# Filler matmuls on the tensor engine during start-up, with the miscellaneous PSUM rotation cut from four banks to three

A Trainium2 kernel in raw Bass, reviewed for correctness before it was run.

## The reference

~~~python
import numpy as np
import jax
import jax.numpy as jnp
def _softmax(x, axis=-1):
    return jax.nn.softmax(x, axis=axis)
def _gelu(x):
    return jax.nn.gelu(x, approximate=True)
def _silu(x):
    return jax.nn.silu(x)
def _sigmoid(x):
    return jax.nn.sigmoid(x)
def _layernorm(x, axis=-1, eps=1e-05):
    m = jnp.mean(x, axis=axis, keepdims=True)
    v = jnp.var(x, axis=axis, keepdims=True)
    return (x - m) / jnp.sqrt(v + eps)
def _scatter_add(tgt, idx, src, axis=0):
    return tgt.at[idx].add(src)
def _segment_sum(src, seg, n):
    return jax.ops.segment_sum(src, seg, n)
kernel_name = 'mk_conv_preact_d2_conv_nchw64_r2_44e20b'
def setup_inputs(seed: int=0):
    np.random.seed(seed)
    _w = jnp.asarray
    def _rec_inputs():
        import jax
        import jax.numpy as jnp
        _gk = jax.random.key(seed)
        x = -0.0009438 + 1 * jax.random.normal(jax.random.fold_in(_gk, 1), (2, 32, 48, 48), jnp.float32)
        return x
    x = _rec_inputs()
    def _L0_conv_setup():
        import jax, jax.numpy as jnp
        from jax import lax
        import numpy as np
        KSIZE = 3
        SCALE = 2
        SOFTMAX_SCALE = 10.0
        EPS = 0.0001
        def prelu(x, a):
            return jnp.where(x >= 0, x, a * x)
        def conv1x1(x, W, b):
            return jnp.einsum('bchw,oc->bohw', x, W) + b[None, :, None, None]
        def extract_patches(x, k, s):
            B, C, H, W = x.shape
            Ho, Wo = (-(-H // s), -(-W // s))
            ph = max(0, (Ho - 1) * s + k - H)
            pw = max(0, (Wo - 1) * s + k - W)
            xp = jnp.pad(x, ((0, 0), (0, 0), (ph // 2, ph - ph // 2), (pw // 2, pw - pw // 2)))
            sl = [xp[:, :, i:i + s * (Ho - 1) + 1:s, j:j + s * (Wo - 1) + 1:s] for i in range(k) for j in range(k)]
            p = jnp.stack(sl, axis=2).reshape(B, C, k, k, Ho, Wo)
            return p.transpose(0, 4, 5, 1, 2, 3).reshape(B, Ho * Wo, C, k, k)
        key = jax.random.key(seed)
        ks = jax.random.split(key, 8)
        B, C, H, W = (2, 32, 48, 48)
        Cr = C // 2
        return {'x': jax.random.normal(ks[0], (B, C, H, W), jnp.float32), 'W1': jax.random.normal(ks[1], (Cr, C), jnp.float32) * 0.1, 'b1': jnp.zeros((Cr,), jnp.float32), 'a1': jnp.full((1,), 0.25, jnp.float32), 'W2': jax.random.normal(ks[2], (Cr, C), jnp.float32) * 0.1, 'b2': jnp.zeros((Cr,), jnp.float32), 'a2': jnp.full((1,), 0.25, jnp.float32), 'Wa': jax.random.normal(ks[3], (C, C), jnp.float32) * 0.1, 'ba': jnp.zeros((C,), jnp.float32), 'aa': jnp.full((1,), 0.25, jnp.float32), 'Wd': jax.random.normal(ks[4], (C, C, 3, 3), jnp.float32) * 0.05, 'bd': jnp.zeros((C,), jnp.float32)}
    _L0_conv_all = _L0_conv_setup()
    _L0_conv_in = {k: v for k, v in _L0_conv_all.items() if k in ('W1', 'b1', 'a1', 'W2', 'b2', 'a2', 'Wa', 'ba', 'aa', 'Wd', 'bd')}
    del _L0_conv_all
    def _L1_conv_setup():
        import jax, jax.numpy as jnp
        import numpy as np
        def _dct2_matrix(n: int) -> jnp.ndarray:
            k = np.arange(n)[:, None].astype(np.float64)
            m = np.arange(n)[None, :].astype(np.float64)
            d = np.cos(np.pi * (2.0 * m + 1.0) * k / (2.0 * n))
            scale = np.full((n, 1), np.sqrt(2.0 / n))
            scale[0, 0] = np.sqrt(1.0 / n)
            return jnp.asarray((scale * d).astype(np.float32))
        key = jax.random.key(seed)
        x = jax.random.normal(key, (32, 32, 112, 112), dtype=jnp.float32)
        return {'x': x}
    _L1_conv_all = _L1_conv_setup()
    _L1_conv_in = {k: v for k, v in _L1_conv_all.items() if k in ()}
    del _L1_conv_all
    return {'x': x, 'L0_conv_W1': _L0_conv_in['W1'], 'L0_conv_b1': _L0_conv_in['b1'], 'L0_conv_a1': _L0_conv_in['a1'], 'L0_conv_W2': _L0_conv_in['W2'], 'L0_conv_b2': _L0_conv_in['b2'], 'L0_conv_a2': _L0_conv_in['a2'], 'L0_conv_Wa': _L0_conv_in['Wa'], 'L0_conv_ba': _L0_conv_in['ba'], 'L0_conv_aa': _L0_conv_in['aa'], 'L0_conv_Wd': _L0_conv_in['Wd'], 'L0_conv_bd': _L0_conv_in['bd']}
def reference(x, L0_conv_W1, L0_conv_b1, L0_conv_a1, L0_conv_W2, L0_conv_b2, L0_conv_a2, L0_conv_Wa, L0_conv_ba, L0_conv_aa, L0_conv_Wd, L0_conv_bd):
    import jax
    import jax.numpy as jnp
    def _L0_conv_ref(x, W1, b1, a1, W2, b2, a2, Wa, ba, aa, Wd, bd):
        import jax, jax.numpy as jnp
        from jax import lax
        import numpy as np
        KSIZE = 3
        SCALE = 2
        SOFTMAX_SCALE = 10.0
        EPS = 0.0001
        def prelu(x, a):
            return jnp.where(x >= 0, x, a * x)
        def conv1x1(x, W, b):
            return jnp.einsum('bchw,oc->bohw', x, W) + b[None, :, None, None]
        def extract_patches(x, k, s):
            B, C, H, W = x.shape
            Ho, Wo = (-(-H // s), -(-W // s))
            ph = max(0, (Ho - 1) * s + k - H)
            pw = max(0, (Wo - 1) * s + k - W)
            xp = jnp.pad(x, ((0, 0), (0, 0), (ph // 2, ph - ph // 2), (pw // 2, pw - pw // 2)))
            sl = [xp[:, :, i:i + s * (Ho - 1) + 1:s, j:j + s * (Wo - 1) + 1:s] for i in range(k) for j in range(k)]
            p = jnp.stack(sl, axis=2).reshape(B, C, k, k, Ho, Wo)
            return p.transpose(0, 4, 5, 1, 2, 3).reshape(B, Ho * Wo, C, k, k)
        B, C, H, W = x.shape
        s, k = (SCALE, KSIZE)
        kernel = s * k
        embed_w = prelu(conv1x1(x, Wa, ba), aa)
        match_in = prelu(conv1x1(x, W1, b1), a1)
        raw_w = extract_patches(embed_w, kernel, s)
        ref = x.reshape(B, C, H // s, s, W // s, s).mean(axis=(3, 5))
        ref = prelu(conv1x1(ref, W2, b2), a2)
        w = extract_patches(ref, k, 1)
        norm = jnp.maximum(jnp.sqrt(jnp.sum(w * w, axis=(2, 3, 4), keepdims=True)), EPS)
        wn = (w / norm).reshape(B, -1, C // 2 * k * k)
        xp = extract_patches(match_in, k, 1).reshape(B, -1, C // 2 * k * k)
        yi = jnp.einsum('blc,bqc->blq', wn, xp)
        yi = jax.nn.softmax(yi * SOFTMAX_SCALE, axis=1)
        L = H // s * (W // s)
        yi = yi.reshape(B, L, H, W)
        def tconv(y, wk):
            wf = jnp.flip(wk, axis=(-2, -1)).transpose(1, 0, 2, 3)
            pad = kernel - 1 - s
            return lax.conv_general_dilated(y[None], wf, (1, 1), ((pad, pad), (pad, pad)), lhs_dilation=(s, s), dimension_numbers=('NCHW', 'OIHW', 'NCHW'))[0]
        yt = jax.vmap(tconv)(yi, raw_w)
        yd = lax.conv_general_dilated(yt, Wd, (2, 2), ((1, 1), (1, 1)), dimension_numbers=('NCHW', 'OIHW', 'NCHW'))
        yd = yd + bd[None, :, None, None]
        return (yd / 6.0)[:, :, :H, :W]
    def _L1_conv_ref(x):
        import jax, jax.numpy as jnp
        import numpy as np
        def _dct2_matrix(n: int) -> jnp.ndarray:
            k = np.arange(n)[:, None].astype(np.float64)
            m = np.arange(n)[None, :].astype(np.float64)
            d = np.cos(np.pi * (2.0 * m + 1.0) * k / (2.0 * n))
            scale = np.full((n, 1), np.sqrt(2.0 / n))
            scale[0, 0] = np.sqrt(1.0 / n)
            return jnp.asarray((scale * d).astype(np.float32))
        B, C, H, W = x.shape
        Dh = _dct2_matrix(H)
        Dw = _dct2_matrix(W)
        y = jnp.einsum('kh,bchw->bckw', Dh, x)
        y = jnp.einsum('lw,bckw->bckl', Dw, y)
        return y
    def _gn(v, G=32, eps=1e-05):
        B_, C_, H_, W_ = v.shape
        g = v.reshape(B_, G, C_ // G, H_, W_)
        m = jnp.mean(g, axis=(2, 3, 4), keepdims=True)
        s = jnp.var(g, axis=(2, 3, 4), keepdims=True)
        return ((g - m) / jnp.sqrt(s + eps)).reshape(v.shape)
    def _ln_c(v, eps=1e-06):
        m = jnp.mean(v, axis=1, keepdims=True)
        s = jnp.var(v, axis=1, keepdims=True)
        return (v - m) / jnp.sqrt(s + eps)
    def _ln_t(v, eps=1e-05):
        m = jnp.mean(v, axis=-1, keepdims=True)
        s = jnp.var(v, axis=-1, keepdims=True)
        return (v - m) / jnp.sqrt(s + eps)
    def _to_tokens(v):
        B_, C_, H_, W_ = v.shape
        return v.reshape(B_, C_, H_ * W_).transpose(0, 2, 1)
    def _from_tokens(t, like):
        B_, C_, H_, W_ = like.shape
        return t.transpose(0, 2, 1).reshape(B_, C_, H_, W_)
    x = x + _L0_conv_ref(_gn(x), L0_conv_W1, L0_conv_b1, L0_conv_a1, L0_conv_W2, L0_conv_b2, L0_conv_a2, L0_conv_Wa, L0_conv_ba, L0_conv_aa, L0_conv_Wd, L0_conv_bd)
    x = x + _L1_conv_ref(_gn(x))
    return x
_drawn_inputs = setup_inputs
def setup_inputs(seed=0):
    import zlib
    import numpy as np
    out = dict(_drawn_inputs(seed))
    spreads = {'L0_conv_b1': (0.0, 0.1),
     'L0_conv_b2': (0.0, 0.1),
     'L0_conv_ba': (0.0, 0.1),
     'L0_conv_bd': (0.0, 0.59)}
    factors = {}
    for name, (base, spread) in spreads.items():
        noise = np.random.default_rng([zlib.crc32(name.encode()), seed]).standard_normal(out[name].shape)
        drawn = base * np.exp(spread * noise) if base else spread * noise
        out[name] = jnp.asarray(drawn.astype(out[name].dtype))
    for name, factor in factors.items():
        out[name] = (out[name] * factor).astype(out[name].dtype)
    return out
~~~

## The kernel before

This version passed the check below.

Parts that the change does not touch are left out, as marked.

~~~python
from contextlib import ExitStack
import concourse.bass as bass
import concourse.mybir as mybir
import numpy as np
F32 = mybir.dt.float32
F32R = mybir.dt.float32r
ALU = mybir.AluOpType
ACT = mybir.ActivationFunctionType
AX = mybir.AxisListType
B, C, H, W = 2, 32, 48, 48
CR = C // 2
Q = H * W
HL, WL = H // 2, W // 2
L = HL * WL
HALF = L // 2
ROWS = 8
CHUNK = ROWS * W
NCH = Q // CHUNK
QUARTER = Q // 4
REFQ = L // 4
GN_EPS = 1e-5
NORM_EPS = 1e-4
SOFTMAX_SCALE = 10.0
TPC = 3
JW = W // TPC
NT = B * NCH * TPC
NG = B * NCH
LAG = 3
FILL = TPC * LAG
KP = WL + 1
PT = (HL + 2) * KP + 2
KROWS = 5
KB = 5
KEYS = [KROWS * KP] * 4 + [(HL - 4 * KROWS) * KP]
ZT = [1, 2, 3, 4, 5, 0]
P0, P1, P2, P3, P4, P5, PAIR0 = 0, 3, 6, 9, 12, 15, (18, 21)
DOWN0, UP5 = 24, 27
COLS01 = 30
NTILES = 32
SLOT = [P0, P1, P2, P3, P4, P5]
SUMS = {"pair0": 0, "z1": 3, "pair2": 6, "z2": 7, "z3": 12, "pair4": 15, "z4": 16, "z5": 21, "z0": 24}
SUMS_EVERY = {"pair0": 1, "z1": 1, "pair2": 2, "z2": 2, "z3": 1, "pair4": 2, "z4": 2, "z5": 1, "z0": 1}
NSUMS = 27
NTILE_EDGES = 3
NPOOL_EDGES = NTILE_EDGES
SUMS_FOR = [6, 12, 15, 21, 24, 27]
GP = W + 2
P_W1, P_W2, P_WA, P_WD = 0, 96, 192, 288
P_B1, P_B2, P_BA, P_A1, P_A2, P_AA, P_BD = 576, 577, 578, 579, 580, 581, 582
NP = 584
HALFQ = Q // 2
BLOCKS = NCH + 2
SHIFTS = [(0, 3), (-1, 3), (1, 2)]
IM2COL = len(SHIFTS) + 3
GROUPS = ((0, 1), (1, 1), (2, 2), (4, 2))
GROUP_OF = [n for n, (_, chunks) in enumerate(GROUPS) for _ in range(chunks)]
EMPTIES = {"mean": "dve", "bias_2": "dve", "bias_1": "dve", "bias_a": "dve", "conv2": "dve", "conv1": "dve", "emb": "dve", "ek": "dve", "norm": "dve", "inorm": "dve", "zn": "act", "d1": "dve",
           "d2": "dve"}
BEFORE = [
    ("xs", 0, (0,)), ("mean", 0, (0,)), ("weights", 0, (0,)), ("bias_2", 0, (0,)), ("xs", 1, (0,)), ("conv2", 0, (0, 1)),
    ("squares", 0, (0,)), ("bias_1", 0, (0,)), ("conv1", 0, (0, 1)), ("mean", 1, (0,)), ("conv1", 0, (2, 3, 4, 5)),
    ("norm", 0, (0,)), ("conv1", 0, (6, 7)), ("inorm", 0, (0, 1)),
    ("ninth", 0, (0,)), ("keys", 0, (0, 1)), ("split", 0, (0, 1))]
SPREAD = [
    ("weights", 1, 1, 0, 1), ("bias_2", 1, 1, 1, 1), ("conv2", 1, 2, 2, 1), ("wst", 0, 1, 2, 1), ("bias_1", 1, 1, 4, 1),
    ("bias_a", 0, 1, 5, 1), ("squares", 1, 1, 6, 1), ("emb", 0, 2, 7, 2), ("conv1", 1, 8, 11, 1.5), ("ek", 0, 2, 14, 2),
    ("norm", 1, 1, 25, 1), ("inorm", 1, 2, 30, 2), ("wst", 1, 1, 31, 1), ("keys", 1, 2, 34, 3), ("bias_a", 1, 1, 34, 1),
    ("residual", 0, 1, 36, 1), ("emb", 1, 2, 39, 2), ("ek", 1, 2, 45, 2), ("residual", 1, 1, 60, 1),
    ("stats", 0, 6, 91, 1), ("deviation", 0, 1, 98, 1), ("x1n", 0, 3, 102, 2), ("zn", 0, 3, 108, 1),
    ("d1", 0, 2, 115, 2), ("d2", 0, 2, 121, 2)]
SPLIT_LEAD = 10
BEHIND_PE = {
    "act": {"conv2": 1, "conv1": 1, "emb": 1, "ek": 1, "zn": 1, "d1": 1},
    "dve": {"mean": 2, "bias_2": 2, "bias_1": 2, "bias_a": 2, "conv2": 2, "conv1": 2, "emb": 2, "ek": 2, "norm": 2,
            "inorm": 2, "keys": 1, "split": 1, "d1": 2, "d2": 2},
    "pool": {"mean": 3, "norm": 3, "squares": 1, "deviation": 1}}
def stages(b, *names):
    return [(name, b, i) for name, n in names for i in range(n)]
def side_jobs():
    before = [(name, b, k) for name, b, parts in BEFORE for k in parts]
    starts = [(first + int(k * pace), name, b, k) for name, b, n, first, pace in SPREAD for k in range(n)]
    starts += [(3 * TPC * g - SPLIT_LEAD, "split", g // NCH, g % NCH) for g in range(2, NG)]
    starts.sort(key=lambda job: job[0])
    gaps = {}
    for eng in ("pe", "act", "dve", "pool"):
        gaps[eng] = {}
        for at, name, b, k in starts:
            at += BEHIND_PE.get(eng, {}).get(name, 0)
            gaps[eng].setdefault(divmod(at, 3), []).append((name, b, k))
    behind = stages(1, ("stats", 6), ("deviation", 1), ("x1n", 3), ("zn", 3), ("d1", 2), ("d2", 2))
    return before, gaps, behind
def sums_done(b, name, jb):
    return NSUMS * b + SUMS[name] + SUMS_EVERY[name] * jb + 1
def program(nc, x, params, dct, x1_copy, out):
    before, gaps, behind = side_jobs()
    steps = TPC * (NG + LAG)
    ordered = before + [job for s in range(steps) for n in range(3) for job in gaps["pe"].get((s, n), [])] + behind
    assert all(max(g)[0] < steps for g in gaps.values())
    plan = [job for job in ordered if job[0] in EMPTIES]
    misc_no = {job: n for n, job in enumerate(plan)}
    convs = [job for job in plan if job[0] in ("conv2", "conv1", "emb")]
    nfour = sum(name in EMPTIES for name, _, _ in before)
    nfour += sum(name in EMPTIES for (s, _), jobs in gaps["pe"].items() if s < FILL for name, _, _ in jobs)
    def emptied(n):
        eng = EMPTIES[plan[n][0]]
        return eng, sum(EMPTIES[name] == eng for name, _, _ in plan[:n + 1])
    with ExitStack() as ctx:
        def sb(name, shape, dt=F32):
            return ctx.enter_context(nc.sbuf_tensor(name, shape, dt))
        def pb(name, shape):
            return ctx.enter_context(nc.psum_tensor(name, shape, F32))
        def sem(name):
            return ctx.enter_context(nc.semaphore(name))
        def sems(name, n=B):
            return [sem(f"{name}{i}") for i in range(n)]
        ident = sb("ident", [128, 128])
        ones = sb("ones", [128, 2])
        par = sb("par", [128, NP])
        wba = sb("wba", [128, 4, C])
        wb1 = [sb(f"wb1{b}", [128, 4, 96]) for b in range(B)]
        wb2 = [sb(f"wb2{b}", [128, 4, 96]) for b in range(B)]
        mask = sb("mask", [128, 4])
        smask = sb("smask", [128, 3, 4])
        comb = sb("comb", [128, 4, C])
        comb1 = sb("comb1", [128, C])
        cosm = sb("cosm", [2 * W, 2 * W])
        cosh = sb("cosh", [2 * W, 2 * W], F32R)
        cosl = sb("cosl", [2 * W, 2 * W], F32R)
        bias = sb("bias", [128, B, 3])
        sbias = sb("sbias", [128, B, 3])
# ... lines 131 to 157 left out
        with ExitStack() as over:
            def tmp(name, shape, dt=F32):
                return over.enter_context(nc.sbuf_tensor(name, shape, dt))
# ... lines 161 to 177 left out
        zt = pb("zt", [128, 2, 512])
        yt = pb("yt", [128, 2, 512])
        pm = pb("pm", [128, 2, 512])
        s_par = sem("params_in")
        s_wz = sem("output_weights_zeroed")
# ... lines 183 to 190 left out
        s_out = sem("stored")
        s_const = sem("constants")
        s_tiles = sem("tile_edges_zeroed")
        s_edge = sem("row_before_zeroed")
# ... lines 195 to 224 left out
        s_inv = sems("inverse_norms")
        s_wsc = sems("keys_scaled")
        s_whi = sems("keys_high")
        s_w = sems("keys_ready")
        s_splith = sem("query_high")
        s_split = sem("query_split")
        s_sc = sem("scores")
        s_mx = sem("max")
        s_ex = sem("exp")
        s_rec = sem("inverse_sum")
        s_pn = sem("softmax")
        s_add = sem("row_sums")
        s_pair = sem("column_pairs")
        s_zt = sem("sums_turned")
        s_ys = sem("sums_copied")
        s_mb = sem("taps_block_done")
        s_fin = sem("x1_chunk")
        s_var2 = sems("variance2")
        s_root2 = sems("inverse_root2")
        s_x1out = sems("x1_stored")
        s_xr = sems("residual_in")
        s_nb = sem("negative_constants")
        s_xd = sems("x1_normalised")
        block = ctx.enter_context(nc.Block())
        def F(ap):
            return ap.bitcast(F32)
        def bank(n):
            if n < nfour:
                return (pm[:, 0, :], pm[:, 1, :], yt[:, 0, :], yt[:, 1, :])[n % 4]
            return pm[:, n % 2, :]
        def wait_emptied(eng, name, b, i):
            who, count = emptied(misc_no[name, b, i])
            eng.wait_ge(s_free[who], count)
        def group(eng, name, b, i):
            n = misc_no[name, b, i]
            eng.wait_ge(s_mf, n + 1)
            return bank(n)
        def strided(ap, start, *dims):
            return bass.AP(ap.tensor, ap.offset + start, [list(ap.ap[0])] + [list(d) for d in dims])
        def place_free(eng):
            eng.wait_ge(s_mf, misc_no["ek", B - 1, 1] + 1)
            for n in range(len(GROUPS)):
                eng.wait_ge(s_mim[n], 16 * len(SHIFTS) * B)
            eng.wait_ge(s_nin[1], 48 * B)
            eng.wait_ge(s_wim[B - 1], 16 * IM2COL)
        def perform(jobs, handlers):
            for name, b, i in jobs:
                if name in handlers:
                    handlers[name](b, i)
        def x1(b):
            return v2[64 + C * b:64 + C * (b + 1), :]
        def scores_of(t):
            return zt if t < FILL and t % 2 else ps
        def tile_of(g, jb):
            t = g % NCH
            return SLOT[t] + jb
        def keys_at(tile, row, n, shift=0):
            at = (row + 1) * KP + 1 + shift
            return nt[:, tile, at:at + n]
        def chunk_rows(src, t, col=0, width=W):
            return strided(src, W * t + col, (W * NCH, ROWS), (1, width))
        def by_tile(chunk):
            return strided(chunk, 0, (JW, ROWS), (JW * ROWS, TPC), (1, JW))
        def every_third_column(src, t):
            return strided(src, CHUNK * t, (W, ROWS), (1, TPC), (TPC, JW))
        def turned(bank, rows):
            return strided(bank[0:rows, :], 1, (GP, ROWS), (1, W))
        def turned_thirds(bank, rows, col):
            return strided(bank[0:rows, :], 1 + col, (GP, ROWS), (TPC, JW))
        def sums_at(b, i):
            return ((P0, 0), (P1, -1), (P2, -1), (P3, -1), (P4, -1), (PAIR0[b], 0))[i]
        def load_quarters(eng, b, first, quarters):
            src = x[b].rearrange("c h w -> c (h w)")
# ... lines 298 to 300 left out
        def _(sp):
# ... lines 302 to 312 left out
            def im2col(image, at, row, size, full, last, cols, done):
                pitch = image.shape[1]
                for k, (dx, n) in enumerate(SHIFTS):
                    src = image[32 * k:32 * k + CR, at + dx:at + dx + size]
                    src = bass.AP(src.tensor, src.offset, [[pitch, CR], [row, n], [1, size]])
                    dst = full[3 * CR * k:3 * CR * k + n * CR, cols]
                    sp.dma_start(dst, src).then_inc(done, 16)
# ... lines 320 to 326 left out
            def ref_patches(b):
                sp.wait_ge(s_const, 6)
                sp.wait_ge(s_wimg[b], 1)
                if b:
                    sp.wait_ge(s_w[b - 1], 2)
                im2col(wimg, 1, WL, L, wim, wim8, slice(0, L), s_wim[b])
            def match_patches(b):
                sp.wait_ge(s_const, 6)
                sp.wait_ge(s_mimg[b], 1)
                for n, (t, chunks) in enumerate(GROUPS):
# ... lines 337 to 393 left out
        def _(pool):
            chain = [0]
            def link(ins):
                chain[0] += 1
                ins.then_inc(pool_chain, 1)
                pool.wait_ge(pool_chain, chain[0])
            link(pool.memset(ident[:, :], 0.0))
            pool.affine_select(out=ident[:, :], in_=ident[:, :], compare_op=ALU.not_equal, fill=1.0, base=0,
                               pattern=[[-1, 128]], channel_multiplier=1).then_inc(s_const, 1)
            pool.memset(ones[:, :], 1.0).then_inc(s_const, 1)
            link(pool.memset(mhalf[:, :], -0.5))
            pool.memset(mimg[:, 0:W + 1], 0.0).then_inc(s_const, 1)
            pool.memset(mimg[:, BLOCKS * CHUNK + 1 - W:], 0.0).then_inc(s_const, 1)
            pool.memset(wimg[:, 0:WL + 1], 0.0).then_inc(s_const, 1)
            pool.memset(wimg[:, WL + 1 + L:], 0.0).then_inc(s_const, 1)
            def shifted_tiles(first, count):
                pool.memset(nt[:, first:first + TPC, KP:PT - KP - 2], 0.0).then_inc(s_blank, 1)
                pool.wait_ge(s_blank, count)
            def zeros():
                pool.memset(wdf[:, :], 0.0).then_inc(s_wz, 1)
                pool.wait_ge(s_wz, 1)
            def pooled(b, _):
                pool.wait_ge(s_x4[b], 16 * 4)
                v = x4[b][:, :].rearrange("p (i u j v) -> p i u j v", u=2, j=WL, v=2)
                if b:
                    pool.wait_ge(s_mf, misc_no["conv2", b - 1, 1] + 1)
                link(pool.tensor_tensor(pairs2[:, :].rearrange("p (i u j) -> p i u j", u=2, j=WL), v[:, :, :, :, 0],
                                        v[:, :, :, :, 1], ALU.add))
# ... lines 422 to 425 left out
            def inverse_root(m, half, var_ready, ready):
                pool.wait_ge(var_ready, 1)
                pool.tensor_tensor(m[:, 3:4], m[:, 1:2], half, ALU.pow).then_inc(ready, 1)
                pool.wait_ge(ready, 1)
            def mean(b, _):
                inverse_root(gm[b][:, :], mhalf[:, :], s_var[b], s_root[b])
            def squares(b, _):
                pool.wait_ge(s_const, 6)
                pool.wait_ge(s_wimg[b], 1)
                if b:
# ... lines 436 to 465 left out
            def total(b, name, jb, dst, to, one, row1, other, row2, rows):
# ... lines 467 to 471 left out
                pool.wait_ge(s_add, sums_done(b, name, jb))
            def shifted_sum(done, count, dst, to, one, row1, other, row2):
                pool.tensor_tensor(keys_at(dst, to, KP * HL, -1), keys_at(one, row1, KP * HL, -1),
                                   keys_at(other, row2, KP * HL, 0), ALU.add).then_inc(done, 1)
                pool.wait_ge(done, count)
            def column_pair(b, i):
                k = NCH * b + i
# ... lines 479 to 492 left out
            def row_sums(g, jb):
                b, t = g // NCH, g % NCH
                if t == 0:
                    return
                pool.wait_ge(s_pn, TPC * g + jb + 1)
                if t == 1:
# ... lines 499 to 512 left out
                    total(b, "pair4", jb, P4 + jb, -1, P4 + jb, -1, P5 + jb, 0, HL + 1)
                    total(b, "z4", jb, P3 + jb, -1, P4 + jb, 0, P3 + jb, -1, HL)
                if t >= 2 and jb == 1:
                    column_pair(b, t - 2)
            def deviation(b, i):
                rows = slice(64 + C * b, 64 + C * (b + 1))
                inverse_root(mv2[rows, :], mhalf[rows, :], s_var2[b], s_root2[b])
            handlers = {"xs": pooled, "mean": mean, "squares": squares, "norm": inverse_norms,
                        "deviation": deviation}
            zeros()
            perform(before, handlers)
            shifted_tiles(DOWN0, 1)
            output_weights()
            pool.wait_ge(s_wd, 9)
            shifted_tiles(UP5, 2)
            for s in range(steps):
                if s < NT:
                    row_sums(s // TPC, s % TPC)
                if s >= TPC * NCH and s // TPC % NCH == 0:
                    wrapped_sums(s // TPC // NCH - 1, s % TPC)
                for n in range(3):
                    perform(gaps["pool"].get((s, n), []), handlers)
            perform(behind, handlers)
        @block.tensor
        def _(pe):
            def misc(name, b, i):
                n = misc_no[name, b, i]
                if n < nfour:
                    if n >= 4:
                        wait_emptied(pe, *plan[n - 4])
                else:
                    wait_emptied(pe, *plan[max(n - 2, nfour - 1)])
                return bank(n)
            def mean(b, _):
                pe.wait_ge(s_stat[b], 1)
                if b == 0:
                    pe.wait_ge(s_comb, 1)
                o = misc("mean", b, 0)
                nc.tensor.matmul(o[:, 0:2], comb[:, :, :].rearrange("p q c -> p (q c)"), mv[:, :], start=True,
                                 stop=True).then_inc(s_mf, 1)
            def bias_2(b, _):
                pe.wait_ge(s_wb2[b], 1)
                o = misc("bias_2", b, 0)
                nc.tensor.matmul(o[0:96, 0:1], wb2[b][:, 0, :], gm[b][:, 2:3], start=True, stop=True).then_inc(s_mf, 1)
            def bias_1(b, _):
                pe.wait_ge(s_wb1[b], 1)
                o = misc("bias_1", b, 0)
                nc.tensor.matmul(o[0:96, 0:1], wb1[b][0:C, 0, :], gm[b][0:C, 0:1], start=True, stop=True).then_inc(s_mf, 1)
            def bias_a(b, _):
                pe.wait_ge(s_wba[b], 1)
                o = misc("bias_a", b, 0)
                nc.tensor.matmul(o[:, 0:1], wba[:, :, :].rearrange("p q c -> p (q c)"), gm[b][:, 0:1], start=True,
                                 stop=True).then_inc(s_mf, 1)
            def conv2(b, i):
                if i == 0:
                    pe.wait_ge(s_wb2[b], 1)
                    pe.wait_ge(s_x2[b], 1)
                o = misc("conv2", b, i)
                for k in range(2):
                    last = nc.tensor.matmul(o[0:96, REFQ * k:REFQ * (k + 1)], wb2[b][:, 2 * i + k, :], x2[:, :],
                                            start=True, stop=True)
                last.then_inc(s_mf, 1)
            def conv1(b, i):
                pe.wait_ge(s_wb1[b], 1)
                pe.wait_ge(s_x4[b], 16 * 4)
                o = misc("conv1", b, i)
                nc.tensor.matmul(o[0:96, 0:HALF], wb1[b][:, i // 2, :], x4[b][:, HALF * (i % 2):HALF * (i % 2 + 1)],
                                 start=True, stop=True).then_inc(s_mf, 1)
            def embed(b, i):
                pe.wait_ge(s_wba[b], 1)
                pe.wait_ge(s_xuv[b], 16 * 4)
                o = misc("emb", b, i)
                nc.tensor.matmul(o[:, 0:HALF], wba[:, :, :].rearrange("p q c -> p (q c)"),
                                 strided(xuv[:, :], HALFQ * i, (2 * W, HL // 2), (2, WL)), start=True,
                                 stop=True).then_inc(s_mf, 1)
            def embed_turned(b, i):
                wait_emptied(pe, "emb", b, 1)
                pe.wait_ge(s_wd, 9)
                o = misc("ek", b, i)
                for k, blk in enumerate(range(4) if i == 0 else range(4, 5)):
                    n, at = KEYS[blk], KROWS * KP * blk
                    last = nc.tensor.matmul(o[0:n, 128 * k:128 * (k + 1)], emb[:, at:at + n], wdf[:, :], start=True,
                                            stop=True)
                last.then_inc(s_mf, 1)
            def norm(b, _):
                pe.wait_ge(s_sv[b], 1)
                pe.wait_ge(s_const, 2)
                o = misc("norm", b, 0)
                for n in range(6):
                    last = nc.tensor.matmul(o[0:96, n:n + 1], sv[:, 96 * n:96 * (n + 1)], ones[0:96, 0:1], start=True,
                                            stop=True)
                last.then_inc(s_mf, 1)
            def inverse_norms(b, i):
                pe.wait_ge(s_inv[b], 1)
                o = misc("inorm", b, i)
                for n in range(3):
                    last = nc.tensor.matmul(o[:, 96 * n:96 * (n + 1)],
                                            nrm[:, 6 + 3 * i + n:7 + 3 * i + n].to_broadcast([96, 128]), ident[0:96, 0:96],
                                            start=True, stop=True)
                last.then_inc(s_mf, 1)
            def scores(t):
# ... lines 614 to 619 left out
                if t > 1:
                    pe.wait_ge(s_ex, t - 1 if t < FILL else t)
                pairs = ((mh, wh), (mh, wl), (ml, wh), (mr, wr))
                for n, (m, w) in enumerate(pairs):
                    for i in range(2):
                        last = nc.tensor.matmul(scores_of(t)[:, i, 0:HALF], m[:, k, cols], w[b][:, HALF * i:HALF * (i + 1)],
                                                start=n == 0, stop=n == 3)
                last.then_inc(s_sc, 1)
            def turn(k, blk):
                b, i = k // NCH, k % NCH
                n, r = KEYS[blk], KROWS * blk
                m = KB * k + blk
                if blk == 0:
                    pe.wait_ge(s_add, NSUMS * b + SUMS_FOR[i])
                    pe.wait_ge(s_pair, k + 1)
                if m >= 2:
                    pe.wait_ge(s_ys, m - 1)
                else:
                    pe.wait_ge(s_ex, FILL)
                z, dr = sums_at(b, i)
                pair = COLS01 + k % 2
                work = [(pair, 0, 0, 0), (pair, 0, 1, -1), (z + 1, dr, 2, -1), (z + 2, dr, 2, 0), (z + 2, dr, 1, 1),
                        (z + 2, dr, 3, -1), (z, dr, -1, 1)]
                for at, (tile, dr, col, shift) in enumerate(work):
                    last = nc.tensor.matmul(turned_thirds(zt[:, m % 2, :], n, col), keys_at(tile, r + dr, n, shift),
                                            ident[:, :], start=at == 0, stop=at == len(work) - 1, is_transpose=True,
                                            skip_group_check=True)
                last.then_inc(s_zt, 1)
            def values(k, blk):
                b, n = k // NCH, KEYS[blk]
                pe.wait_ge(s_ys, KB * k + blk + 1)
                if blk == 0:
                    if k % NCH == 0:
                        wait_emptied(pe, "ek", b, 1)
                    if k == 0:
                        wait_emptied(pe, *plan[nfour - 1])
                    if k >= 2:
                        pe.wait_ge(s_fin, 4 * (k - 1))
                nc.tensor.matmul(yt[:, k % 2, 0:CHUNK], ek[b][0:n, blk, :], ys[0:n, blk, :], start=blk == 0,
                                 stop=blk == KB - 1).then_inc(s_mb, 1)
            def x1_turned(b, i):
                part = slice(64 + C * b, 64 + C * (b + 1))
                pe.wait_ge(s_xd[b], i + 1)
                o = misc("zn", b, i)
                for k in range(16):
                    at = W * (16 * i + k)
                    last = nc.tensor.transpose(o[0:W, C * k:C * (k + 1)], xd[part, at:at + W], ident[part, part])
                last.then_inc(s_mf, 1)
            def cosine_w(b, i):
                pe.wait_ge(s_cos, 16)
                wait_emptied(pe, "zn", b, 2)
                o = misc("d1", b, i)
                for k in range(8):
                    c = 16 * i + 2 * k
                    last = nc.tensor.matmul(o[0:2 * H, W * k:W * (k + 1)], zn[:, c:c + 2, :].rearrange("w c h -> w (c h)"),
                                            cosm[0:W, 0:W], start=True, stop=True)
                last.then_inc(s_mf, 1)
            def cosine_h(b, i):
                pe.wait_ge(s_cosl, 1)
                wait_emptied(pe, "d1", b, i)
                o = misc("d2", b, i)
                cols = slice(CHUNK * i, CHUNK * (i + 1))
                for n, (lhs, rhs) in enumerate(((cosh, d1h), (cosh, d1l), (cosl, d1h))):
                    last = nc.tensor.matmul(o[0:2 * H, 0:CHUNK], lhs[:, :], rhs[:, cols], start=n == 0, stop=n == 2)
                last.then_inc(s_mf, 1)
            handlers = {"mean": mean, "bias_2": bias_2, "bias_1": bias_1, "bias_a": bias_a, "conv2": conv2, "conv1": conv1,
                        "emb": embed, "ek": embed_turned, "norm": norm,
                        "inorm": inverse_norms, "zn": x1_turned, "d1": cosine_w, "d2": cosine_h}
            perform(before, handlers)
            scores(0)
            for s in range(steps):
                k, j = s // TPC - LAG, s % TPC
                if s + 1 < NT:
                    scores(s + 1)
                perform(gaps["pe"].get((s, 0), []), handlers)
                if k >= 0 and j == 0:
                    turn(k, 0)
                    if k:
                        values(k - 1, 4)
                perform(gaps["pe"].get((s, 1), []), handlers)
                if k >= 0 and j == 0:
                    turn(k, 1)
                if k >= 0 and j == 1:
                    values(k, 0)
                    turn(k, 2)
                if k >= 0 and j == 2:
                    values(k, 2)
                    turn(k, 4)
                perform(gaps["pe"].get((s, 2), []), handlers)
                if k >= 0 and j == 1:
                    values(k, 1)
                    turn(k, 3)
                if k >= 0 and j == 2:
                    values(k, 3)
            values(NG - 1, 4)
            perform(behind, handlers)
        @block.scalar
        def _(act):
            def zeros():
                act.wait_ge(s_const, 2)
                def zero(dst, done):
                    shape = list(dst.shape)
                    one = strided(ones[0:shape[0], :], 0, *[(0, n) for n in shape[1:]])
                    nc.scalar.activation(dst, one, ACT.Copy, scale=0.0).then_inc(done, 1)
                zero(nt[:, :, 0:KP], s_tiles)
                zero(nt[:, :, PT - KP - 2:], s_tiles)
                zero(strided(nt[:, 0, :], KP, (PT, DOWN0), (KP, HL)), s_tiles)
                for b in range(B):
                    zero(wr[b][:, :], s_zero)
                zero(mr[:, :, :], s_zero)
            def ninth_taps(b, _):
                act.wait_ge(s_const, 6)
                act.wait_ge(s_mimg[b], 1)
                at = 1 + 2 * CHUNK + SHIFTS[2][0]
# ... lines 734 to 741 left out
            def slant(name, b, i, rows, which):
                o = group(act, name, b, i)
                k = convs.index((name, b, i))
                wait_emptied(act, ("bias_1", "bias_2", "bias_a")[which], b, 0)
                if k >= 2:
                    wait_emptied(act, *convs[k - 2])
# ... lines 748 to 763 left out
            def squares(b, _):
                if b:
                    return
                act.wait_ge(s_const, 6)
                act.wait_ge(s_wimg[b], 1)
                n = L + 2 * WL
# ... lines 770 to 803 left out
            def cosine_w(b, i):
# ... lines 805 to 807 left out
                nc.scalar.activation(d1h[:, CHUNK * i:CHUNK * (i + 1)], o[0:2 * H, 0:CHUNK], ACT.Copy).then_inc(s_d1h, 1)
            handlers = {"ninth": ninth_taps, "residual": residual, "conv2": lambda b, i: slant("conv2", b, i, 96, 1),
                        "conv1": lambda b, i: slant("conv1", b, i, 96, 0),
                        "emb": lambda b, i: slant("emb", b, i, 128, 2),
                        "squares": squares, "keys": keys_high, "split": query_high,
                        "zn": x1_turned, "d1": cosine_w}
            load_quarters(nc.scalar, 0, 2, 2)
# ... lines 815 to 817 left out
            zeros()
            perform(before, handlers)
            exp(0)
            for s in range(steps):
                if s < FILL:
                    softmax(s)
                if s + 1 < NT:
                    exp(s + 1)
                perform(gaps["act"].get((s, 0), []), handlers)
                perform(gaps["act"].get((s, 1), []), handlers)
                if FILL <= s + 1 < NT:
                    softmax(s + 1)
                perform(gaps["act"].get((s, 2), []), handlers)
            perform(behind, handlers)
        @block.vector
        def _(dve):
# ... lines 834 to 844 left out
            def statistics(b, _):
# ... lines 846 to 848 left out
                if b:
                    dve.wait_ge(s_mf, misc_no["mean", b - 1, 0] + 1)
                link(nc.vector.bn_aggr(mv[:, :], bnst[:, :, :]))
                nc.vector.scalar_tensor_tensor(out=mv[:, 1:2], in0=mv[:, 0:1], scalar=mv[:, 0:1], in1=mv[:, 1:2],
                                               op0=ALU.mult, op1=ALU.add).then_inc(s_stat[b], 1)
            def mean(b, _):
                o = group(dve, "mean", b, 0)
                link(nc.vector.tensor_copy(gm[b][:, 0:1], o[:, 0:1]))
                link(nc.vector.scalar_tensor_tensor(out=gm[b][:, 2:3], in0=gm[b][:, 0:1], scalar=gm[b][:, 0:1],
# ... lines 858 to 861 left out
            def constants():
                dve.wait_ge(s_const, 1)
                quarters = strided(ident[:, :], 0, (1, C), (C, 4))
                link(nc.vector.tensor_reduce(comb1[:, :], quarters, AX.X, ALU.add))
                nc.vector.tensor_scalar_mul(comb[:, :, :], strided(comb1[:, :], 0, (0, 4), (1, C)), 0.25).then_inc(s_comb, 1)
                link(nc.vector.tensor_reduce(mask[:, :], ident[:, :].rearrange("p (q c) -> p q c", c=C), AX.X, ALU.add))
                link(nc.vector.memset(emb[:, :], 0.0))
            def slope_signs():
# ... lines 870 to 877 left out
                nc.vector.tensor_scalar_mul(smask[:, 0, :], mask[:, :], sign[:, 0:1]).then_inc(s_smask, 1)
            def weights(b, _):
                if b == 0:
                    slope_signs()
# ... lines 882 to 905 left out
            def prelu(name, b, i, rows, which, dst):
# ... lines 907 to 910 left out
                nc.vector.scalar_tensor_tensor(out=dst, in0=o[0:rows, 0:HALF].rearrange("p (h w) -> p h w", w=w),
                                               scalar=bias[0:rows, b, which:which + 1],
                                               in1=slanted[0:rows, k % 2, :].rearrange("p (h w) -> p h w", w=w),
                                               op0=ALU.add, op1=ALU.max).then_inc(s_free["dve"], 1)
            def ref_image(b, i):
                if b and i == 0:
# ... lines 917 to 919 left out
                at = WL + 1 + HALF * i
                prelu("conv2", b, i, 96, 1, wimg[:, at:at + HALF].rearrange("p (h w) -> p h w", w=WL))
                if i == 1:
                    wait_emptied(dve, "conv2", b, 1)
                    edges(wimg[:, WL:], WL, HL, s_wimg[b])
            def match_image(b, i):
                if i == 0:
                    dve.wait_ge(s_const, 4)
                    if b:
                        for n in range(len(GROUPS)):
# ... lines 930 to 932 left out
                at = CHUNK + 1 + W * i
                prelu("conv1", b, i, 96, 0, strided(mimg[:, :], at, (CHUNK, NCH), (1, W)))
                if i == ROWS - 1:
                    wait_emptied(dve, "conv1", b, i)
                    n, last = CHUNK - W, CHUNK * (BLOCKS - 1)
                    nc.vector.tensor_copy(mimg[:, 1 + W:1 + CHUNK],
# ... lines 939 to 982 left out
            def maximum(t):
                dve.wait_ge(s_sc, t + 1)
                nc.vector.tensor_reduce(negm[:, t % 2:t % 2 + 1], scores_of(t)[:, :, 0:HALF], AX.XY, ALU.max,
                                        negate=True).then_inc(s_mx, 1)
            def inverse_sum(t):
                k = t % 2
# ... lines 989 to 997 left out
            def finish(k, n):
# ... lines 999 to 1006 left out
                image = strided(x1(b), W * (t + si) + sj, (W * NCH, rows), (1, cols))
                tap = strided(yt[C * n:C * (n + 1), k % 2, :], 0, (W, rows), (1, cols))
                nc.vector.scalar_tensor_tensor(out=image, in0=tap, scalar=1.0 / 6.0, in1=image, op0=ALU.mult,
                                               op1=ALU.add).then_inc(s_fin, 1)
                dve.wait_ge(s_fin, 4 * k + n + 1)
            def x1_rows(b):
                return slice(64 + C * b, 64 + C * (b + 1))
            def x1_statistics(b, i):
                row_statistics(x1(b), x1_rows(b), bnst2, (i,))
# ... lines 1016 to 1038 left out
            def result(b, i):
# ... lines 1040 to 1043 left out
                nc.vector.tensor_tensor(res[b][:, cols], o[0:2 * H, 0:CHUNK], xr[b][:, cols],
                                        ALU.add).then_inc(s_free["dve"], 1)
            handlers = {"xs": statistics, "mean": mean, "weights": weights, "wst": embedding_weights,
                        "bias_2": lambda b, i: biases("bias_2", b, 96, 1),
                        "bias_1": lambda b, i: biases("bias_1", b, 96, 0),
                        "bias_a": lambda b, i: biases("bias_a", b, 128, 2),
                        "conv2": ref_image, "conv1": match_image, "emb": embed, "ek": embed_keys, "norm": norms,
# ... lines 1051 to 1090 left out
def kernel(**inputs):
# ... lines 1092 to 1114 left out
    ins = [nc.dram_tensor(n, v.shape, F32, kind="ExternalInput").ap() for n, v in arrays.items()]
    out = nc.dram_tensor("out", (B, C, H, W), F32, kind="ExternalOutput").ap()
    x1_copy = nc.dram_tensor("x1_copy", (B, C, H * W), F32, kind="Internal").ap()
# ... lines 1118 to 1120 left out
~~~

## The change

The tensor engine idles often before the main loop and during its first nine steps, so its clock gate falls back to half rate. The change issues dummy matmuls of `ident` with itself in those gaps, in batches of 8, 20 and 20 before the loop and twice five per step while `s < FILL`. To give them a place to write, `yt[:, 1, :]` leaves the rotation of miscellaneous results, which now cycles through `pm` 0, `pm` 1 and `yt` 0. The waits change from `plan[n - 4]` to `plan[n - 3]` to match.

~~~diff
--- before.py
+++ after.py
@@ -56,20 +56,21 @@
 GROUP_OF = [n for n, (_, chunks) in enumerate(GROUPS) for _ in range(chunks)]
 EMPTIES = {"mean": "dve", "bias_2": "dve", "bias_1": "dve", "bias_a": "dve", "conv2": "dve", "conv1": "dve", "emb": "dve", "ek": "dve", "norm": "dve", "inorm": "dve", "zn": "act", "d1": "dve",
            "d2": "dve"}
 BEFORE = [
-    ("xs", 0, (0,)), ("mean", 0, (0,)), ("weights", 0, (0,)), ("bias_2", 0, (0,)), ("xs", 1, (0,)), ("conv2", 0, (0, 1)),
+    ("xs", 0, (0,)), ("busy", 0, (8,)), ("mean", 0, (0,)), ("busy", 1, (20,)), ("weights", 0, (0,)), ("bias_2", 0, (0,)), ("xs", 1, (0,)), ("conv2", 0, (0, 1)),
     ("squares", 0, (0,)), ("bias_1", 0, (0,)), ("conv1", 0, (0, 1)), ("mean", 1, (0,)), ("conv1", 0, (2, 3, 4, 5)),
     ("norm", 0, (0,)), ("conv1", 0, (6, 7)), ("inorm", 0, (0, 1)),
-    ("ninth", 0, (0,)), ("keys", 0, (0, 1)), ("split", 0, (0, 1))]
+    ("ninth", 0, (0,)), ("busy", 2, (20,)), ("keys", 0, (0, 1)), ("split", 0, (0, 1))]
 SPREAD = [
     ("weights", 1, 1, 0, 1), ("bias_2", 1, 1, 1, 1), ("conv2", 1, 2, 2, 1), ("wst", 0, 1, 2, 1), ("bias_1", 1, 1, 4, 1),
     ("bias_a", 0, 1, 5, 1), ("squares", 1, 1, 6, 1), ("emb", 0, 2, 7, 2), ("conv1", 1, 8, 11, 1.5), ("ek", 0, 2, 14, 2),
     ("norm", 1, 1, 25, 1), ("inorm", 1, 2, 30, 2), ("wst", 1, 1, 31, 1), ("keys", 1, 2, 34, 3), ("bias_a", 1, 1, 34, 1),
     ("residual", 0, 1, 36, 1), ("emb", 1, 2, 39, 2), ("ek", 1, 2, 45, 2), ("residual", 1, 1, 60, 1),
     ("stats", 0, 6, 91, 1), ("deviation", 0, 1, 98, 1), ("x1n", 0, 3, 102, 2), ("zn", 0, 3, 108, 1),
     ("d1", 0, 2, 115, 2), ("d2", 0, 2, 121, 2)]
 SPLIT_LEAD = 10
+IDLE = 5
 BEHIND_PE = {
     "act": {"conv2": 1, "conv1": 1, "emb": 1, "ek": 1, "zn": 1, "d1": 1},
     "dve": {"mean": 2, "bias_2": 2, "bias_1": 2, "bias_a": 2, "conv2": 2, "conv1": 2, "emb": 2, "ek": 2, "norm": 2,
             "inorm": 2, "keys": 1, "split": 1, "d1": 2, "d2": 2},
@@ -98,10 +99,10 @@
     assert all(max(g)[0] < steps for g in gaps.values())
     plan = [job for job in ordered if job[0] in EMPTIES]
     misc_no = {job: n for n, job in enumerate(plan)}
     convs = [job for job in plan if job[0] in ("conv2", "conv1", "emb")]
-    nfour = sum(name in EMPTIES for name, _, _ in before)
-    nfour += sum(name in EMPTIES for (s, _), jobs in gaps["pe"].items() if s < FILL for name, _, _ in jobs)
+    nthree = sum(name in EMPTIES for name, _, _ in before)
+    nthree += sum(name in EMPTIES for (s, _), jobs in gaps["pe"].items() if s < FILL for name, _, _ in jobs)
     def emptied(n):
         eng = EMPTIES[plan[n][0]]
         return eng, sum(EMPTIES[name] == eng for name, _, _ in plan[:n + 1])
     with ExitStack() as ctx:
@@ -248,10 +249,10 @@
         block = ctx.enter_context(nc.Block())
         def F(ap):
             return ap.bitcast(F32)
         def bank(n):
-            if n < nfour:
-                return (pm[:, 0, :], pm[:, 1, :], yt[:, 0, :], yt[:, 1, :])[n % 4]
+            if n < nthree:
+                return (pm[:, 0, :], pm[:, 1, :], yt[:, 0, :])[n % 3]
             return pm[:, n % 2, :]
         def wait_emptied(eng, name, b, i):
             who, count = emptied(misc_no[name, b, i])
             eng.wait_ge(s_free[who], count)
@@ -536,14 +537,18 @@
         @block.tensor
         def _(pe):
             def misc(name, b, i):
                 n = misc_no[name, b, i]
-                if n < nfour:
-                    if n >= 4:
-                        wait_emptied(pe, *plan[n - 4])
+                if n < nthree:
+                    if n >= 3:
+                        wait_emptied(pe, *plan[n - 3])
                 else:
-                    wait_emptied(pe, *plan[max(n - 2, nfour - 1)])
+                    wait_emptied(pe, *plan[max(n - 2, nthree - 1)])
                 return bank(n)
+            def busy(_, count):
+                pe.wait_ge(s_const, 1)
+                for _ in range(count):
+                    nc.tensor.matmul(yt[:, 1, 384:512], ident[:, :], ident[:, :], start=True, stop=True)
             def mean(b, _):
                 pe.wait_ge(s_stat[b], 1)
                 if b == 0:
                     pe.wait_ge(s_comb, 1)
@@ -651,9 +656,9 @@
                 if blk == 0:
                     if k % NCH == 0:
                         wait_emptied(pe, "ek", b, 1)
                     if k == 0:
-                        wait_emptied(pe, *plan[nfour - 1])
+                        wait_emptied(pe, *plan[nthree - 1])
                     if k >= 2:
                         pe.wait_ge(s_fin, 4 * (k - 1))
                 nc.tensor.matmul(yt[:, k % 2, 0:CHUNK], ek[b][0:n, blk, :], ys[0:n, blk, :], start=blk == 0,
                                  stop=blk == KB - 1).then_inc(s_mb, 1)
@@ -681,9 +686,9 @@
                 cols = slice(CHUNK * i, CHUNK * (i + 1))
                 for n, (lhs, rhs) in enumerate(((cosh, d1h), (cosh, d1l), (cosl, d1h))):
                     last = nc.tensor.matmul(o[0:2 * H, 0:CHUNK], lhs[:, :], rhs[:, cols], start=n == 0, stop=n == 2)
                 last.then_inc(s_mf, 1)
-            handlers = {"mean": mean, "bias_2": bias_2, "bias_1": bias_1, "bias_a": bias_a, "conv2": conv2, "conv1": conv1,
+            handlers = {"busy": busy, "mean": mean, "bias_2": bias_2, "bias_1": bias_1, "bias_a": bias_a, "conv2": conv2, "conv1": conv1,
                         "emb": embed, "ek": embed_turned, "norm": norm,
                         "inorm": inverse_norms, "zn": x1_turned, "d1": cosine_w, "d2": cosine_h}
             perform(before, handlers)
             scores(0)
@@ -695,9 +700,13 @@
                 if k >= 0 and j == 0:
                     turn(k, 0)
                     if k:
                         values(k - 1, 4)
+                if s < FILL:
+                    busy(s, IDLE)
                 perform(gaps["pe"].get((s, 1), []), handlers)
+                if s < FILL:
+                    busy(s, IDLE)
                 if k >= 0 and j == 0:
                     turn(k, 1)
                 if k >= 0 and j == 1:
                     values(k, 0)
~~~

## The check

The check is the build for the chip, then a run in the instruction-level simulator with its race detector on. The run must end, and the outputs must be finite and agree with the reference within bounds. The ways it can end:

A. it passes
B. a data race: two accesses to the same memory (SBUF, PSUM or DRAM) that nothing orders, a PSUM bank conflict among them
C. a semaphore race: a wait that different increments can meet, or an increment or clear that is not ordered with a wait and can change what the wait sees
D. deadlock or hang: instructions wait on each other for ever, whether the build finds the cycle, the simulator stops, or the run times out
E. NaN or inf turns up in an output or on the way
F. wrong values: finite, but they differ from the reference by more than the check allows
G. a read of memory that was never written or still holds another tile's data, or an access out of bounds
H. the build refuses the kernel: no space, an operand or instruction that the hardware rules do not allow, or a check of the builder such as low-precision accumulation
I. the chip stops the program with an error

## The review, before the run

**Filler destination.** `busy` writes `yt[:, 1, 384:512]`. After the change `bank(n)` returns only `pm[:, 0]`, `pm[:, 1]` and `yt[:, 0]`, so no misc job and no reader through `group` touches `yt` bank 1.

The next user of that bank is `values(1, 0)`. It runs at step 3·(1+3)+1 = 13, while fillers stop after step 8. Both are on the tensor engine, whose matmuls complete in program order. `values` writes columns 0:384, and `finish` reads at most 8·48 = 384 columns, so filler results are never read.

Each filler has `start=True, stop=True`. The PSUM page of the Trainium skill says a first matmul clears the written-bits of its whole bank. No accumulation group is open in `yt` 1 before step 13, so nothing is lost. Repeated writes to one address come from a single in-order engine.

**Filler operands.** `pe.wait_ge(s_const, 1)` covers the `affine_select` that finishes `ident`. The vector engine's `constants()` already uses the same wait for the same data. No later writer of `ident` is visible. Operands are fp32, 128×128, and fit one bank.

**Dispatch.** `("busy", 0, (8,))` becomes `("busy", 0, 8)`, so `count` is 8. The name is not in `EMPTIES`, so `plan`, `misc_no` and the `s_mf` and `s_free` counts do not move. Other engines have no such handler, and `perform` skips it. Fillers increment no semaphore.

**Three-bank reuse.** Jobs n, n-1 and n-2 occupy different banks, and job n waits for n-3 to be emptied. All early jobs are emptied by `dve` in plan order, since their common delay of 2 preserves order. A count therefore covers all earlier jobs. The scalar engine's `slant` read precedes the vector engine's `prelu`, which consumes `slanted` and then increments `s_free["dve"]`.

**Hand-over to two banks.** There are 17 jobs before the loop and 18 at positions below 27, so `nthree` = 35.
- Job 34 uses `pm` 1 (34 % 3 = 1), and job 33 uses `pm` 0.
- Job 35 uses `pm` 1 and waits for job 34.
- Job 36 uses `pm` 0 and also waits for 34, hence for 33.
- Job 37 waits for 35.
- The last user of `yt` 0 is job 32, and `values(0, 0)` waits for `plan[nthree - 1]`.

**Deadlock from the tighter wait.** This deserves the least trust. The vector engine empties a job two thirds of a step after its tensor position.
- Job 20 (position 4) needs job 17 (emptied at 3).
- Job 27 (14) needs 24 (13).
- Job 28 (15) needs 25 (14).
- Job 29 (16) needs 26 (16), with no slack.
- Job 30 (17) needs 27 (16).
- Job 31 (18) needs 28 (17).

For job 29, the tensor engine has already issued `scores(6)` and the matmul of job 26. The scalar engine's slant of job 26 is at position 15, behind `exp(6)`, which needs the maximum of scores 6. Nothing visible on that path needs tensor work later than position 16. The vector loop itself is not shown, but scores, maximum and exp appear to share a one-step lead.

Before the loop, the vector engine empties in the order the tensor engine fills. Job 3 now waits for `mean` 0. The pool's `pooled(1)` waits for job 3, but the pool finishes `mean` 0 first. Job 10 waits for `mean` 1, whose inputs need nothing later than job 7. No cycle appears.

**Remaining points.** All visible uses of `nfour` are renamed. The new waits are stricter, so earlier orderings survive, and output arithmetic is unchanged. PSUM allocation is unchanged.

Chances: A 91%, B 3%, C 1%, D 2%, E 0.5%, F 1%, G 0.5%, H 1%, I 0%.

Forecast: A.

## The result

The version passed the check.

## An earlier try

An earlier version of this change failed with a data race:

~~~text
PsumBankConflict: PSUM bank conflict (core 0): DVE READ(yt) and the earlier PE WRITE(yt) both use PSUM bank 5, partitions 0-31, and nothing orders them: the earlier instruction is PE instruction #66 and engine DVE is only synchronized with PE instructions through #53. Two engines may not access one 2048-byte PSUM bank within the same 32-partition quadrant at the same time, reads included and whether or not their bytes overlap (here partitions 0-127 on PE and 0-127 on DVE): the bank is one single-ported RAM per partition and the hardware does not arbitrate. On trn2 the NEFF runs to completion and NRT reports TRAINIUM_NC_ERROR_TYPE_PSUM_COLLISION (NRT_EXEC_COMPLETED_WITH_ERR, code 1004), a colliding read can return corrupted data and a colliding Activation or DVE write is mostly dropped; measured for every pairing of a PE write, an Activation read or write and a DVE read or write in one block, clean across quadrants and across banks. Order the two with a semaphore wait, or put them on different banks. (neuron-cc's scheduler fences such pairs, in a pass concourse does not run; Tile serializes the accesses to each PSUM bank.)
[cut]
~~~

From that version to this one:

~~~diff
--- before.py
+++ after.py
@@ -94,20 +94,20 @@
     return NSUMS * b + SUMS[name] + SUMS_EVERY[name] * jb + 1
 def program(nc, x, params, dct, x1_copy, out):
     before, gaps, behind = side_jobs()
     steps = TPC * (NG + LAG)
     ordered = before + [job for s in range(steps) for n in range(3) for job in gaps["pe"].get((s, n), [])] + behind
     assert all(max(g)[0] < steps for g in gaps.values())
     plan = [job for job in ordered if job[0] in EMPTIES]
     misc_no = {job: n for n, job in enumerate(plan)}
     convs = [job for job in plan if job[0] in ("conv2", "conv1", "emb")]
-    nfour = sum(name in EMPTIES for name, _, _ in before)
-    nfour += sum(name in EMPTIES for (s, _), jobs in gaps["pe"].items() if s < FILL for name, _, _ in jobs)
+    nthree = sum(name in EMPTIES for name, _, _ in before)
+    nthree += sum(name in EMPTIES for (s, _), jobs in gaps["pe"].items() if s < FILL for name, _, _ in jobs)
     def emptied(n):
         eng = EMPTIES[plan[n][0]]
         return eng, sum(EMPTIES[name] == eng for name, _, _ in plan[:n + 1])
     with ExitStack() as ctx:
         def sb(name, shape, dt=F32):
             return ctx.enter_context(nc.sbuf_tensor(name, shape, dt))
         def pb(name, shape):
             return ctx.enter_context(nc.psum_tensor(name, shape, F32))
         def sem(name):
@@ -244,20 +244,20 @@
         s_root2 = sems("inverse_root2")
         s_x1out = sems("x1_stored")
         s_xr = sems("residual_in")
         s_nb = sem("negative_constants")
         s_xd = sems("x1_normalised")
         block = ctx.enter_context(nc.Block())
         def F(ap):
             return ap.bitcast(F32)
         def bank(n):
-            if n < nfour:
-                return (pm[:, 0, :], pm[:, 1, :], yt[:, 0, :], yt[:, 1, :])[n % 4]
+            if n < nthree:
+                return (pm[:, 0, :], pm[:, 1, :], yt[:, 0, :])[n % 3]
             return pm[:, n % 2, :]
         def wait_emptied(eng, name, b, i):
             who, count = emptied(misc_no[name, b, i])
             eng.wait_ge(s_free[who], count)
         def group(eng, name, b, i):
             n = misc_no[name, b, i]
             eng.wait_ge(s_mf, n + 1)
             return bank(n)
         def strided(ap, start, *dims):
@@ -532,23 +532,23 @@
                 if s >= TPC * NCH and s // TPC % NCH == 0:
                     wrapped_sums(s // TPC // NCH - 1, s % TPC)
                 for n in range(3):
                     perform(gaps["pool"].get((s, n), []), handlers)
             perform(behind, handlers)
         @block.tensor
         def _(pe):
             def misc(name, b, i):
                 n = misc_no[name, b, i]
-                if n < nfour:
-                    if n >= 4:
-                        wait_emptied(pe, *plan[n - 4])
+                if n < nthree:
+                    if n >= 3:
+                        wait_emptied(pe, *plan[n - 3])
                 else:
-                    wait_emptied(pe, *plan[max(n - 2, nfour - 1)])
+                    wait_emptied(pe, *plan[max(n - 2, nthree - 1)])
                 return bank(n)
             def busy(_, count):
                 pe.wait_ge(s_const, 1)
                 for _ in range(count):
                     nc.tensor.matmul(yt[:, 1, 384:512], ident[:, :], ident[:, :], start=True, stop=True)
             def mean(b, _):
                 pe.wait_ge(s_stat[b], 1)
                 if b == 0:
                     pe.wait_ge(s_comb, 1)
@@ -651,19 +651,19 @@
                                             skip_group_check=True)
                 last.then_inc(s_zt, 1)
             def values(k, blk):
                 b, n = k // NCH, KEYS[blk]
                 pe.wait_ge(s_ys, KB * k + blk + 1)
                 if blk == 0:
                     if k % NCH == 0:
                         wait_emptied(pe, "ek", b, 1)
                     if k == 0:
-                        wait_emptied(pe, *plan[nfour - 1])
+                        wait_emptied(pe, *plan[nthree - 1])
                     if k >= 2:
                         pe.wait_ge(s_fin, 4 * (k - 1))
                 nc.tensor.matmul(yt[:, k % 2, 0:CHUNK], ek[b][0:n, blk, :], ys[0:n, blk, :], start=blk == 0,
                                  stop=blk == KB - 1).then_inc(s_mb, 1)
             def x1_turned(b, i):
                 part = slice(64 + C * b, 64 + C * (b + 1))
                 pe.wait_ge(s_xd[b], i + 1)
                 o = misc("zn", b, i)
                 for k in range(16):
~~~

## Which parts matter

Each of these was run through the same check:

- the change without its part at lines 60 to 63 (from `("xs", 0, (0,)), ("mean", 0, (0,)), ("weights", 0, (0,)), ("bias_2", 0`) of the kernel before: passed the check

## Why

**The bank of the fillers.** `busy` writes `yt[:, 1, 384:512]` and increments no semaphore, so no other engine can wait for a filler itself; at best it waits for the increment of a later matmul. The write is safe only if nothing on another engine touches that bank while fillers may run. In the passing version `bank(n)` returns `(pm[:, 0, :], pm[:, 1, :], yt[:, 0, :])[n % 3]` for `n < nthree` and a bank of `pm` for later jobs, so no miscellaneous result, and no reader that goes through `group`, is in `yt` 1.

The earlier try decides this point. It had the same fillers with the old rotation, which still contained `yt[:, 1, :]`, and it failed with "DVE READ(yt) and the earlier PE WRITE(yt) both use PSUM bank 5". The diff from that try to this version changes only the rotation and the waits that follow from it.

The numbers in the message can be counted out, if they count matmuls from 1 (an assumption). The matmuls before job 15, `inorm` (0, 0), add up to 50: 8 fillers, 1 for `mean` 0, 20 fillers, 1 for `bias_2`, 4 for `conv2`, 1 for `bias_1`, 2 for `conv1`, 1 for `mean` 1, 4 for `conv1`, 6 for `norm`, 2 for `conv1`. Job 15 issues 51 to 53, and 53 carries the increment of `s_mf`. Job 16 issues 54 to 56, and the batch of 20 fillers is 57 to 76.

So #66 is a filler. With `n % 4`, job 15 was in `yt` 1. The vector engine knew of the tensor engine only through #53, and read a bank that the fillers write, with nothing to order the two. With `n % 3`, job 15 is in `pm` 0.

**Separate columns were no protection.** The `inorm` matmuls write columns 0 to 287 and the fillers write 384 to 511. The conflict is over the bank and quadrant, "whether or not their bytes overlap".

**Reuse within three banks.** Job n waits through `wait_emptied(pe, *plan[n - 3])`. All 35 early jobs are emptied by "dve" in plan order, so a count on `s_free["dve"]` covers all earlier jobs. Keeping `n - 4` beside `n % 3` would let a matmul write a bank whose previous result may still be being read (not run).

**Hand-over to two banks.** `nthree` is 17 + 18 = 35. Job 34 is in `pm` 1 and job 35 also takes `pm` 1. The wait is on `plan[max(n - 2, nthree - 1)]`, which is job 34. Without the `max`, that wait would name only job 33, and the reuse of `pm` 1 after job 34 would rest on other waits, such as the wait of job 35, `inorm` (1, 0), on `s_inv` (not run). `values(0, 0)` waits for `plan[nthree - 1]`, which covers job 32, the last in `yt` 0.

**Later use of `yt` 1.** `values(1, 0)` is issued at step 13, and the in-loop fillers stop after step 8. Both are on the tensor engine, in program order. No accumulation group is open there while the fillers run with `start=True`.

**Tighter waits.** Job 29 at position 16 needs job 26, which the vector engine empties at position 16. That is the smallest slack among the early jobs issued in the loop, and the passing run shows that it closes no cycle.

**What is not settled.** The run without the `BEFORE` part also passed, so the three-bank rotation holds with the in-loop fillers alone. No run put only in-loop fillers beside four banks. Jobs 19, 23, 27 and 31 would then be in `yt` 1, so a conflict is likely there too (not run).

## On a chip

The pass does not show that the fillers keep the array at full rate, or that they gain time. The TensorE page of the Trainium skill describes a free-running activity window of about 3.4 µs, so whether 8, 20 or 5 fillers bridge a given gap has to be measured on a chip.

## The review in hindsight

The review was right. The deciding step was its first: "no misc job and no reader through `group` touches `yt` bank 1". That is exactly the condition whose absence broke the earlier try. Its count of 35 early jobs and its hand-over at jobs 34 to 36 agree with the code.

The same section says that `values` "writes columns 0:384" and that "filler results are never read". Both are true, but they bear on wrong values and not on a bank conflict. The earlier try shows that separate columns in one bank do not help: the message says the conflict stands "whether or not their bytes overlap". What carries the argument is that no other engine accesses the bank while fillers run, and that `values(1, 0)` comes after the last filler in tensor-engine order. The review gave both, so its conclusion stands.

It noted under Dispatch that fillers increment no semaphore, but did not tie this to why the bank left the rotation: in the earlier try the vector engine was synchronised only through #53, so nothing ordered its read against the later fillers.

## What to carry to other kernels

When filler or warm-up matmuls are added, give them a PSUM bank that no other engine accesses while they can run; unused columns of a shared bank are not enough, because conflicts are judged by bank and quadrant. A filler that increments no semaphore gives another engine nothing of its own to wait for, so check whether a wait on a later matmul's increment orders that engine's access after it. When a bank is taken out of a rotation, change the modulus and the reuse distance in the wait together, and check the jobs on either side of the boundary where the rotation hands over to the next one with numbers.
